# A change to a kernel

A Trainium2 kernel in Tile for eight cores. Each change is traced through the code before it is run; then its result is given, and at the end why.

## The inputs

From the reference program:

~~~python
kernel_name = 'mk_prb_d1_jaxref_r8_8176f8'
~~~

The reference program's inputs, by name, type and shape, before any split over the cores:

~~~text
L0_attn_h: bfloat16 [4, 512, 128]
L0_attn_Wq: bfloat16 [128, 1024]
L0_attn_Wk: bfloat16 [128, 1024]
L0_attn_Wv: bfloat16 [128, 1024]
L0_attn_Wo: bfloat16 [1024, 128]
L0_attn_gamma: bfloat16 [128]
L0_attn_beta: bfloat16 [128]
L0_ffn_router_w: bfloat16 [8, 128]
L0_ffn_gate_w: bfloat16 [8, 128, 256]
L0_ffn_gate_b: bfloat16 [8, 256]
L0_ffn_up_w: bfloat16 [8, 128, 256]
L0_ffn_up_b: bfloat16 [8, 256]
L0_ffn_down_w: bfloat16 [8, 256, 128]
L0_ffn_down_b: bfloat16 [8, 128]
~~~

## The kernel

This version passes the check below.

~~~python
import math
from concourse import bass, mybir
from concourse.libnrt import (
    PhysicalAddress,
    get_dma_mask_from_physical,
    logical_to_physical_core_id,
)
FP32 = mybir.dt.float32
BF16 = mybir.dt.bfloat16
U32 = mybir.dt.uint32
ACT = mybir.ActivationFunctionType
OP = mybir.AluOpType
AX = mybir.AxisListType
CORES = 8
P = 128
D = 128
NH = 8
DH = 64
TOK = 512
NE = 8
LN_EPS = 1e-5
WARM = 8
SUM_MAX = 2.0**60
SUM_MIN = 2.0**-60
MANUAL = {mybir.EngineType.PE, mybir.EngineType.DVE, mybir.EngineType.Activation}
SCALE = 1.0 / math.sqrt(DH)
def input_shard_spec():
    return {
        "L0_attn_h": (("core_a", "core_b"), None, None),
    }
def _peer(arm, rank):
    logical = arm.logical - arm.logical % CORES + rank
    phys = logical_to_physical_core_id(logical, arm.node_id_4, trn_type="TRN2")
    return PhysicalAddress.from_phys(phys), get_dma_mask_from_physical(arm.pa.phys, phys)
def kernel(tc, ins, outs):
    from contextlib import ExitStack
    nc = tc.nc
    h = ins["L0_attn_h"]
    out = outs[0]
    groups = [list(range(CORES))]
    with ExitStack() as ctx:
        cp = ctx.enter_context(tc.sbuf_pool(name="const", bufs=1))
        fp = ctx.enter_context(tc.sbuf_pool(name="fall", bufs=2))
        wp = ctx.enter_context(tc.sbuf_pool(name="work", bufs=3))
        dp = ctx.enter_context(tc.tile_pool(name="dram", bufs=1, space=bass.MemoryType.DRAM))
        big = ctx.enter_context(tc.psum_pool(name="big", bufs=3))
        sm = ctx.enter_context(tc.psum_pool(name="sm", bufs=2))
        x = cp.tile([P, 4, D], BF16, name="x")
        nc.sync.dma_start(
            out=x[:].rearrange("p (f n) d -> p f (n d)", n=2),
            in_=h[0, :, :].rearrange("(f p n) d -> p f (n d)", f=2, n=2),
        )
        wk = cp.tile([P, 512], BF16, name="wk")
        wq = cp.tile([P, 512], BF16, name="wq")
        wv = cp.tile([P, 512], BF16, name="wv")
        wo = cp.tile([P, 4, D], BF16, name="wo")
        hs = nc.sync.partition_id() % 2
        nc.sync.dma_start(out=wk[:], in_=ins["L0_attn_Wk"][:, bass.ds(hs * 512, 512)])
        nc.sync.dma_start(out=wq[:], in_=ins["L0_attn_Wq"][:, bass.ds(hs * 512, 512)])
        nc.sync.dma_start(out=wv[:], in_=ins["L0_attn_Wv"][:, bass.ds(hs * 512, 512)])
        rw = cp.tile([NE, D], BF16, name="rw")
        nc.sync.dma_start(out=rw[:], in_=ins["L0_ffn_router_w"][:, :])
        gw = cp.tile([P, NE, 256], BF16, name="gw")
        uw = cp.tile([P, NE, 256], BF16, name="uw")
        dw = cp.tile([P, NE, 2, D], BF16, name="dw")
        gb = cp.tile([P, NE, 2], BF16, name="gb")
        ub = cp.tile([P, NE, 256], BF16, name="ub")
        db = cp.tile([P, D], BF16, name="db")
        gam = cp.tile([P, D], BF16, name="gam")
        nc.sync.dma_start(out=wo[:], in_=ins["L0_attn_Wo"][bass.ds(hs * 512, 512), :].rearrange("(c p) d -> p c d", p=P))
        nc.sync.dma_start(out=gw[:], in_=ins["L0_ffn_gate_w"].rearrange("e d f -> d e f"))
        nc.sync.dma_start(out=uw[:], in_=ins["L0_ffn_up_w"].rearrange("e d f -> d e f"))
        with nc.allow_non_contiguous_dma(reason="bias columns"):
            nc.sync.dma_start(out=gb[:], in_=ins["L0_ffn_gate_b"].rearrange("e (p c) -> p e c", c=2))
        nc.sync.dma_start(out=dw[:], in_=ins["L0_ffn_down_w"].rearrange("e (p c) d -> p e c d", c=2))
        nc.sync.dma_start(out=gam[:], in_=ins["L0_attn_gamma"][:].partition_broadcast(P))
        nc.scalar.preload_act_table_set("natural_log_exp_and_others")
        ident = cp.tile([P, P], BF16, name="ident")
        nc.vector.memset(ident[:], 0.0)
        ones = cp.tile([P, TOK], BF16, name="ones")
        nc.vector.memset(ones[:], 1.0)
        eps = cp.tile([P, 1], FP32, name="eps")
        nc.vector.memset(eps[:], LN_EPS)
        mhalf = cp.tile([P, 2], FP32, name="mhalf")
        nc.vector.memset(mhalf[:], -0.5)
        identf = cp.tile([P, P], FP32, name="identf")
        halfid = cp.tile([P, P], BF16, name="halfid")
        nc.gpsimd.affine_select(
            out=ident[:], in_=ident[:], compare_op=OP.not_equal, fill=1.0, base=0,
            pattern=[[-1, P]], channel_multiplier=1,
        )
        nc.gpsimd.memset(ub[:].bitcast(FP32), 0.0)
        nc.gpsimd.memset(db[:], 0.0)
        nc.sync.dma_start(out=db[32:33, :], in_=ins["L0_attn_beta"][:].unsqueeze(0))
        nc.sync.dma_start(out=ub[0:1, :, :], in_=ins["L0_ffn_up_b"][:, :].unsqueeze(0))
        nc.sync.dma_start(out=db[0:NE, :], in_=ins["L0_ffn_down_b"][:, :])
        hp = nc.gpsimd.partition_id() % 2
        hv = nc.vector.partition_id() % 2
        vaug = cp.tile([P, 4, NH, DH + 1], BF16, name="vaug")
        iota = cp.tile([P, 2, NE], FP32, name="iota")
        recv = cp.tile([P, CORES, 2 * D], BF16, name="recv")
        prcv = cp.tile([P, 2 * D + 2], BF16, name="prcv")
        warm = big.tile([P, 2, TOK], FP32, name="big")
        for _ in range(WARM):
            nc.tensor.matmul(warm[:, 0, :], lhsT=ones[:, 0:P], rhs=ones[:], start=True, stop=True)
        st = cp.tile([P, 4, 6], FP32, name="st")
        mv = cp.tile([P, 4, 3], FP32, name="mv")
        xn = cp.tile([P, 4, D], BF16, name="xn")
        xnT = cp.tile([P, TOK], BF16, name="xnT")
        for hf in range(2):
            for t in (2 * hf, 2 * hf + 1):
                nc.vector.bn_stats(st[:, t, :], x[:, t, :])
                nc.vector.bn_aggr(mv[:, t, 0:2], st[:, t, :])
            ts = slice(2 * hf, 2 * hf + 2)
            nc.scalar.activation(mv[:, ts, 2], mv[:, ts, 1], ACT.Ln, bias=eps[:, 0:1])
            nc.scalar.activation(mv[:, ts, 2], mv[:, ts, 2], ACT.Exp, scale=-0.5)
        rwT = cp.tile([P, NE], BF16, name="rwT")
        xT = cp.tile([P, 256], BF16, name="xT")
        xo = cp.tile([P, 2, D], BF16, name="xo")
        nc.gpsimd.tensor_copy(xo[:], x[:, bass.ds(hp * 2, 2), :])
        with tc.manual_schedule(engines=MANUAL):
            for t in range(4):
                nc.vector.tensor_scalar(
                    xn[:, t, :], x[:, t, :], mv[:, t, 0:1], mv[:, t, 2:3], OP.subtract, OP.mult
                )
            for hf in range(2):
                pt = sm.tile([P, 256], BF16, name="sm")
                for k, t in enumerate((2 * hf, 2 * hf + 1)):
                    nc.tensor.transpose(pt[:, k * P : (k + 1) * P], xn[:, t, :], ident[:])
                if hf == 0:
                    nc.scalar.copy(xnT[:, hf * 256 : (hf + 1) * 256], pt[:])
                else:
                    nc.vector.tensor_copy(xnT[:, hf * 256 : (hf + 1) * 256], pt[:])
            prt = big.tile([P, 256 + NE], BF16, name="big")
            nc.tensor.transpose(prt[:, 256 : 256 + NE], rw[:], ident[0:NE, 0:NE])
            for t in range(2):
                nc.tensor.transpose(prt[:, t * P : (t + 1) * P], xo[:, t, :], ident[:])
            nc.vector.tensor_copy(rwT[:], prt[:, 256 : 256 + NE])
            nc.vector.tensor_copy(xT[:], prt[:, 0:256])
        mvo = cp.tile([P, 2, 3], FP32, name="mvo")
        xnTo = cp.tile([P, 256], BF16, name="xnTo")
        nc.gpsimd.tensor_copy(identf[:], ident[:])
        nc.gpsimd.tensor_scalar(halfid[:], ident[:], 0.5, None, OP.mult)
        nc.gpsimd.memset(vaug[:, :, :, DH : DH + 1], 1.0)
        for e in range(NE):
            nc.gpsimd.memset(iota[:, :, e], float(e))
        nc.gpsimd.tensor_copy(mvo[:], mv[:, bass.ds(hp * 2, 2), :])
        nc.gpsimd.tensor_copy(xnTo[:], xnT[:, bass.ds(hp * 256, 256)])
        nc.gpsimd.memset(recv[:].bitcast(FP32), 0.0)
        raw = cp.tile([P, 3, NE], FP32, name="raw")
        lg = cp.tile([P, 2, NE], FP32, name="lg")
        top = cp.tile([P, 2, 8], FP32, name="top")
        idx = cp.tile([P, 2, 8], U32, name="idx")
        idxf = cp.tile([P, 2, 2], FP32, name="idxf")
        ex = cp.tile([P, 2, NE], FP32, name="ex")
        zs = cp.tile([P, 2], FP32, name="zs")
        m0 = cp.tile([P, 2, NE], FP32, name="m0")
        m1 = cp.tile([P, 2, NE], FP32, name="m1")
        pe = cp.tile([P, 2, NE], FP32, name="pe")
        ss = cp.tile([P, 2], FP32, name="ss")
        peT = cp.tile([P, 256], BF16, name="peT")
        nc.gpsimd.memset(peT[:], 0.0)
        nc.gpsimd.memset(peT[32:33, :], 1.0)
        pdr = dp.tile([NE, 256], BF16, name="pdr")
        pbc = cp.tile([P, NE, 256], BF16, name="pbc")
        xnp = cp.tile([P, NE, 256], BF16, name="xnp")
        gbf = cp.tile([P, NE, 2], FP32, name="gbf")
        def bc(ap):
            return ap.unsqueeze(2).to_broadcast([P, 2, NE])
        def router_raw():
            pl = sm.tile([P, 3, NE], FP32, name="sm")
            nc.tensor.matmul(pl[:, 2, :], lhsT=ones[:, 0:P], rhs=rwT[:], start=True, stop=True)
            for t in range(2):
                nc.tensor.matmul(pl[:, t, :], lhsT=xT[:, t * P : (t + 1) * P], rhs=rwT[:], start=True, stop=True)
            nc.vector.tensor_copy(raw[:], pl[:])
        def router_top():
            nc.gpsimd.tensor_tensor(m0[:], raw[:, 2:3, :].to_broadcast([P, 2, NE]), bc(mvo[:, :, 0]), OP.mult)
            nc.gpsimd.tensor_tensor(lg[:], raw[:, 0:2, :], m0[:], OP.subtract)
            for t in range(2):
                nc.vector.max(top[:, t, :], lg[:, t, :])
            for t in range(2):
                nc.vector.max_index(idx[:, t, :], top[:, t, :], lg[:, t, :])
            nc.vector.tensor_copy(idxf[:], idx[:, :, 0:2])
            nc.vector.tensor_tensor(m0[:], iota[:], idxf[:, :, 0:1].to_broadcast([P, 2, NE]), OP.is_equal)
            nc.vector.tensor_tensor(m1[:], iota[:], idxf[:, :, 1:2].to_broadcast([P, 2, NE]), OP.is_equal)
            nc.gpsimd.tensor_tensor(lg[:], lg[:], bc(top[:, :, 0]), OP.subtract)
            nc.gpsimd.tensor_tensor(lg[:], lg[:], bc(mvo[:, :, 2]), OP.mult)
            nc.gpsimd.tensor_tensor(m0[:], m0[:], m1[:], OP.add)
        def router_exp():
            nc.scalar.activation(ex[:], lg[:], ACT.Exp)
        def router_probs():
            nc.gpsimd.tensor_tensor(pe[:], ex[:], m0[:], OP.mult)
            nc.vector.reduce_sum(zs[:], ex[:], axis=AX.X)
            nc.vector.reduce_sum(ss[:], pe[:], axis=AX.X)
            nc.vector.scalar_tensor_tensor(ss[:], zs[:], 1e-9, ss[:], OP.mult, OP.add)
            nc.vector.reciprocal(ss[:], ss[:])
            nc.gpsimd.tensor_tensor(pe[:], pe[:], bc(ss[:]), OP.mult)
        def router_spread():
            ppt = sm.tile([NE, 256], FP32, name="sm")
            for t in range(2):
                nc.tensor.transpose(ppt[:, t * P : (t + 1) * P], pe[:, t, :], identf[:])
            nc.vector.tensor_copy(peT[0:NE, :], ppt[:])
            nc.sync.dma_start(out=pdr[:], in_=peT[0:NE, :])
            for q in range(2):
                es = slice(q * 4, q * 4 + 4)
                nc.sync.dma_start(
                    out=pbc[:, es, :].rearrange("p e t -> p (e t)"),
                    in_=pdr[es, :].rearrange("e t -> (e t)").partition_broadcast(P),
                )
            nc.gpsimd.tensor_copy(gbf[:], gb[:])
            for e in range(NE):
                nc.gpsimd.tensor_tensor(xnp[:, e, :], xnTo[:], pbc[:, e, :], OP.mult)
        qT = cp.tile([P, 4, TOK], BF16, name="qT")
        kT = cp.tile([P, 4, TOK], BF16, name="kT")
        at = cp.tile([P, 4, NH * DH], BF16, name="at")
        atT = cp.tile([P, 4, TOK], BF16, name="atT")
        rinv = cp.tile([P, NH, 4], FP32, name="rinv")
        pts = [cp.tile([P, 4, 2, TOK], BF16, name=f"pt{c}") for c in range(4)]
        def qk0():
            quarter = []
            for i in range(4):
                if i < 2:
                    quarter.append(sm.tile([P, 256], FP32, name="sm")[:])
                else:
                    quarter.append(big.tile([P, 2, TOK], FP32, name="big")[:, 0, 0:256])
            for i in range(4):
                cols = slice((i % 2) * 256, (i % 2) * 256 + 256)
                w, dst = ((wq, qT), (wk, kT))[i // 2]
                nc.tensor.matmul(quarter[i], lhsT=w[:, 0:P], rhs=xnT[:, cols], start=True, stop=True)
                if i % 2 == 0:
                    nc.scalar.copy(dst[:, 0, cols], quarter[i])
                else:
                    nc.vector.tensor_copy(dst[:, 0, cols], quarter[i])
        def project(w, dst, c):
            pq = sm.tile([P, TOK], FP32, name="sm")
            nc.tensor.matmul(pq[:], lhsT=w[:, c * P : (c + 1) * P], rhs=xnT[:], start=True, stop=True)
            nc.vector.tensor_copy(dst[:, c, :], pq[:])
        def vproj(t):
            pv = sm.tile([P, TOK], FP32, name="sm")
            nc.tensor.matmul(pv[:], lhsT=xnT[:, t * P : (t + 1) * P], rhs=wv[:], start=True, stop=True)
            nc.vector.tensor_copy(vaug[:, t, :, 0:DH], pv[:].rearrange("p (n d) -> p n d", n=NH))
        def scores(c, jc):
            ps = big.tile([P, 2, TOK], FP32, name="big")
            for k in range(2):
                r = slice(k * DH, (k + 1) * DH)
                nc.tensor.matmul(
                    ps[:, k, :], lhsT=kT[r, c, jc * P : (jc + 1) * P], rhs=qT[r, c, :],
                    start=True, stop=True,
                )
            nc.scalar.activation(pts[c][:, jc, :, :], ps[:], ACT.Exp, scale=SCALE)
        def pvmul(n):
            c, k = divmod(n, 2)
            po = sm.tile([P, 4, DH + 1], FP32, name="sm")
            for it in range(4):
                for jc in range(4):
                    nc.tensor.matmul(
                        po[:, it, :], lhsT=pts[c][:, jc, k, it * P : (it + 1) * P], rhs=vaug[:, jc, n, :],
                        start=jc == 0, stop=jc == 3,
                    )
            nc.vector.reciprocal(rinv[:, n, :], po[:, :, DH])
            nc.vector.tensor_mul(
                at[:, :, n * DH : (n + 1) * DH], po[:, :, 0:DH],
                rinv[:, n, :].unsqueeze(2).to_broadcast([P, 4, DH]),
            )
        def turn(c):
            pa = sm.tile([P, TOK], BF16, name="sm")
            for it in range(4):
                nc.tensor.transpose(pa[:, it * P : (it + 1) * P], at[:, it, c * P : (c + 1) * P], ident[:])
            nc.vector.tensor_copy(atT[:, c, :], pa[:])
        hT = cp.tile([P, NE, 2, 256], BF16, name="hT")
        pgs = {}
        def gate_up(e):
            if e == NE - 1:
                pair = [big.tile([P, 2, 2, 256], FP32, name="big") for _ in range(2)]
                pg = [pair[0][:, 0, :, :], pair[1][:, 0, :, :]]
            else:
                both = big.tile([P, 2, 2, 256], FP32, name="big")
                pg = [both[:, 0, :, :], both[:, 1, :, :]]
            for c in range(2):
                nc.tensor.matmul(pg[0][:, c, :], lhsT=gw[:, e, c::2], rhs=xnTo[:], start=True, stop=True)
            for c in range(2):
                nc.tensor.matmul(pg[1][:, c, :], lhsT=uw[:, e, c::2], rhs=xnp[:, e, :], start=True, stop=False)
                nc.tensor.matmul(pg[1][:, c, :], lhsT=ub[:, e, c::2], rhs=pbc[:, e, :], start=False, stop=True)
            pgs[e] = pg
        def hidden(e):
            pg = pgs.pop(e)
            sg = wp.tile([P, 2, 256], BF16, name="sg")
            for c in range(2):
                nc.scalar.activation(sg[:, c, :], pg[0][:, c, :], ACT.Silu, bias=gbf[:, e, c : c + 1])
                if e == NE - 1:
                    nc.vector.tensor_mul(hT[:, e, c, :], pg[1][:, c, :], sg[:, c, :])
            if e < NE - 1:
                nc.vector.tensor_mul(hT[:, e, :, :], pg[1], sg[:])
        def down(e):
            for c in range(2):
                for t in range(2):
                    nc.tensor.matmul(
                        pd[:, t, :], lhsT=hT[:, e, c, t * P : (t + 1) * P], rhs=dw[:, e, c, :],
                        start=False, stop=(e == NE - 1 and t == 1 and c == 1),
                    )
        good = cp.tile([P, 2], BF16, name="good")
        ext = cp.tile([P, 2], FP32, name="ext")
        flag = cp.tile([1, 1], U32, name="flag")
        def check_sums():
            sums = rinv[:].rearrange("p n t -> p (n t)")
            nc.vector.tensor_reduce(ext[:, 0:1], sums, axis=AX.X, op=OP.max)
            nc.vector.tensor_reduce(ext[:, 1:2], sums, axis=AX.X, op=OP.min)
            nc.vector.tensor_scalar(ext[:, 0:1], ext[:, 0:1], 1.0 / SUM_MIN, None, OP.is_le)
            nc.vector.scalar_tensor_tensor(
                good[:], ext[:, 1:2].to_broadcast([P, 2]), 1.0 / SUM_MAX, ext[:, 0:1].to_broadcast([P, 2]),
                OP.is_ge, OP.mult,
            )
            pc = sm.tile([P, 2], FP32, name="sm")
            nc.tensor.matmul(pc[:], lhsT=ones[:, 0:P], rhs=good[:], start=True, stop=True)
            nc.vector.tensor_copy(psend[:, 2 * D : 2 * D + 2], pc[:])
        psend = cp.tile([P, 2 * D + 2], BF16, name="psend")
        y = cp.tile([P, 2, D], FP32, name="y")
        with tc.manual_schedule(engines=MANUAL | {mybir.EngineType.Pool}):
            qk0()
            project(wk, kT, 1)
            project(wq, qT, 1)
            scores(0, 0)
            scores(0, 1)
            router_raw()
            vproj(0)
            scores(0, 2)
            scores(0, 3)
            vproj(1)
            router_top()
            vproj(2)
            vproj(3)
            scores(1, 0)
            router_exp()
            scores(1, 1)
            project(wk, kT, 2)
            project(wq, qT, 2)
            router_probs()
            scores(1, 2)
            scores(1, 3)
            pvmul(0)
            pvmul(1)
            scores(2, 0)
            scores(2, 1)
            router_spread()
            project(wk, kT, 3)
            project(wq, qT, 3)
            scores(2, 2)
            scores(2, 3)
            turn(0)
            pvmul(2)
            pvmul(3)
            scores(3, 0)
            scores(3, 1)
            turn(1)
            pvmul(4)
            pvmul(5)
            scores(3, 2)
            scores(3, 3)
            turn(2)
            gate_up(0)
            gate_up(1)
            pvmul(6)
            pvmul(7)
            gate_up(2)
            turn(3)
            check_sums()
            pw = sm.tile([P, 4, D], FP32, name="sm")
            nc.tensor.matmul(
                pw[:].rearrange("p n d -> p (n d)"), lhsT=halfid[:], rhs=xn[:].rearrange("p n d -> p (n d)"),
                start=True, stop=False,
            )
            for c in range(4):
                for it in range(4):
                    nc.tensor.matmul(
                        pw[:, it, :], lhsT=atT[:, c, it * P : (it + 1) * P], rhs=wo[:, c, :],
                        start=False, stop=(c == 3 and it == 3),
                    )
            hidden(0)
            hidden(1)
            nc.vector.tensor_copy(
                psend[:, 0 : 2 * D].rearrange("p (n d) -> p n d", n=2), pw[:, bass.ds(2 - hv * 2, 2), :]
            )
        res = cp.tile([P, 2, D], BF16, name="res")
        st2 = cp.tile([P, 2, 6], FP32, name="st2")
        mv2 = cp.tile([P, 2, 2], FP32, name="mv2")
        rs2 = cp.tile([P, 2], FP32, name="rs2")
        def norm_stats():
            nc.vector.tensor_add(
                y[:], pw[:, bass.ds(hv * 2, 2), :], prcv[:, 0 : 2 * D].rearrange("p (n d) -> p n d", n=2)
            )
            nc.vector.tensor_tensor(flag[:], psend[0:1, 2 * D : 2 * D + 1], prcv[0:1, 2 * D : 2 * D + 1], OP.add)
            row_stats()
        def row_stats():
            for t in range(2):
                nc.vector.bn_stats(st2[:, t, :], y[:, t, :])
            for t in range(2):
                nc.vector.bn_aggr(mv2[:, t, :], st2[:, t, :])
            nc.gpsimd.tensor_scalar(rs2[:], mv2[:, :, 1], LN_EPS, None, OP.add)
            nc.gpsimd.tensor_tensor(rs2[:], rs2[:], mhalf[:], OP.pow)
        def norm_apply():
            for t in range(2):
                nc.gpsimd.tensor_scalar(
                    y[:, t, :], y[:, t, :], mv2[:, t, 0:1], rs2[:, t : t + 1], OP.subtract, OP.mult
                )
            nc.gpsimd.tensor_tensor(y[:], y[:], gam[:].unsqueeze(1).to_broadcast([P, 2, D]), OP.mult)
        def attention_with_max():
            nc.gpsimd.tensor_copy(y[:], xn[:, bass.ds(hp * 2, 2), :])
            with tc.For_i(0, 8 * P, P, hint_engines=()) as c:
                cs = bass.ds(c, P)
                fw = fp.tile([P, 4, P], BF16, name="fw")
                for i, w in enumerate(("L0_attn_Wk", "L0_attn_Wq", "L0_attn_Wv")):
                    nc.sync.dma_start(out=fw[:, i, :], in_=ins[w][:, cs])
                nc.sync.dma_start(out=fw[:, 3, :], in_=ins["L0_attn_Wo"][cs, :])
                fk = fp.tile([P, TOK], BF16, name="fk")
                fq = fp.tile([P, 256], BF16, name="fq")
                fv = fp.tile([P, 4, P], BF16, name="fv")
                fa = fp.tile([P, 2, P], BF16, name="fa")
                pk = big.tile([P, 2, TOK], FP32, name="big")
                nc.tensor.matmul(pk[:, 0, :], lhsT=fw[:, 0, :], rhs=xnT[:], start=True, stop=True)
                nc.vector.tensor_copy(fk[:], pk[:, 0, :])
                nc.tensor.matmul(pk[:, 1, 0:256], lhsT=fw[:, 1, :], rhs=xnTo[:], start=True, stop=True)
                nc.vector.tensor_copy(fq[:], pk[:, 1, 0:256])
                pv = big.tile([P, 4, P], FP32, name="big")
                for t in range(4):
                    nc.tensor.matmul(
                        pv[:, t, :], lhsT=xnT[:, t * P : (t + 1) * P], rhs=fw[:, 2, :], start=True, stop=True
                    )
                nc.vector.tensor_copy(fv[:], pv[:])
                for k in range(2):
                    r = slice(k * DH, (k + 1) * DH)
                    for t in range(2):
                        ps = big.tile([P, TOK], FP32, name="big")
                        nc.tensor.matmul(
                            ps[:], lhsT=fq[r, t * P : (t + 1) * P], rhs=fk[r, :], start=True, stop=True
                        )
                        fm = fp.tile([P, 3], FP32, name="fm")
                        nc.vector.tensor_reduce(fm[:, 0:1], ps[:], axis=AX.X, op=OP.max)
                        nc.vector.tensor_scalar(fm[:, 1:2], fm[:, 0:1], -SCALE, None, OP.mult)
                        fe = fp.tile([P, TOK], BF16, name="fe")
                        nc.scalar.activation(
                            fe[:], ps[:], ACT.Exp, bias=fm[:, 1:2], scale=SCALE, accum_out=fm[:, 2:3]
                        )
                        nc.vector.reciprocal(fm[:, 2:3], fm[:, 2:3])
                        pt = big.tile([P, 4, P], BF16, name="big")
                        for j in range(4):
                            nc.tensor.transpose(pt[:, j, :], fe[:, j * P : (j + 1) * P], ident[:])
                        ft = fp.tile([P, 4, P], BF16, name="ft")
                        nc.vector.tensor_copy(ft[:], pt[:])
                        po = big.tile([P, DH], FP32, name="big")
                        for j in range(4):
                            nc.tensor.matmul(po[:], lhsT=ft[:, j, :], rhs=fv[:, j, r], start=j == 0, stop=j == 3)
                        nc.vector.tensor_scalar(fa[:, t, r], po[:], fm[:, 2:3], None, OP.mult)
                for t in range(2):
                    pt = big.tile([P, P], BF16, name="big")
                    nc.tensor.transpose(pt[:], fa[:, t, :], ident[:])
                    ft = fp.tile([P, P], BF16, name="ft")
                    nc.vector.tensor_copy(ft[:], pt[:])
                    po = big.tile([P, D], FP32, name="big")
                    nc.tensor.matmul(po[:], lhsT=ft[:], rhs=fw[:, 3, :], start=True, stop=True)
                    nc.vector.tensor_add(y[:, t, :], y[:, t, :], po[:])
            row_stats()
            norm_apply()
        with tc.collective(replica_groups=groups, shared_outs=[prcv[:], recv[:]], sems=3) as cc:
            s_pair, s_near, s_far = cc.sems
            for arm in tc.SwitchCoreId([mybir.EngineType.Pool], n=512):
                rank = arm.logical % CORES
                pa_, mask = _peer(arm, rank ^ 1)
                cc.remote_dma(
                    prcv[:], psend[:], remote_sem=s_pair, pid=pa_.pnc, routing_id=pa_.rid, dma_engine_mask=mask
                )
            cc.wait_inc(s_pair, 16, acquire=[prcv[:]])
            pd = sm.tile([P, 2, D], FP32, name="sm")
            with tc.manual_schedule(engines=MANUAL):
                for t in range(2):
                    nc.tensor.matmul(pd[:, t, :], lhsT=ident[:], rhs=xo[:, t, :], start=t == 0, stop=False)
                    nc.tensor.matmul(pd[:, t, :], lhsT=peT[:, t * P : (t + 1) * P], rhs=db[:], start=False, stop=False)
                gate_up(3)
                down(0)
                hidden(2)
                gate_up(4)
                down(1)
                norm_stats()
                for e in range(3, NE):
                    hidden(e)
                    if e + 2 < NE:
                        gate_up(e + 2)
                    down(e - 1)
                    if e == 3:
                        norm_apply()
                    if e == 5:
                        safe = nc.values_load(flag[0:1, 0:1], min_val=0, max_val=2 * P)
            with tc.If(safe < 2 * P, preferred_fallthrough_block=False):
                attention_with_max()
            with tc.manual_schedule(engines=MANUAL):
                down(NE - 1)
                nc.vector.tensor_add(res[:], y[:], pd[:])
            for arm in tc.SwitchCoreId([mybir.EngineType.Pool], n=512):
                rank = arm.logical % CORES
                if rank == 0:
                    cc.wait_inc(s_near, 16 * 3, acquire=[recv[:, 1:4, :]])
                    cc.wait_inc(s_far, 8 * 4, acquire=[recv[:, 4:8, :]])
                else:
                    pa_, mask = _peer(arm, 0)
                    cc.remote_dma(
                        recv[:, rank, :], res[:].rearrange("p n d -> p (n d)"), remote_sem=s_near if rank < 4 else s_far,
                        pid=pa_.pnc, routing_id=pa_.rid, dma_engine_mask=mask,
                    )
        rows = out[:, :, :].flatten_outer_dims().rearrange("(r p n) d -> p r (n d)", p=P, n=2)
        nc.scalar.dma_start(out=rows[:, 0, :], in_=res[:].rearrange("p n d -> p (n d)"))
        nc.sync.dma_start(out=rows[:, 1:4, :], in_=recv[:, 1:4, :])
        nc.scalar.dma_start(out=rows[:, 4:8, :], in_=recv[:, 4:8, :])
~~~

## The check

Each version is built for the chip and then run in the instruction-level simulator with its race detector on. The run must end, and the outputs must be finite and agree with the reference within bounds. A version can fail by a data race, a semaphore race, a deadlock, NaN or inf, wrong values, a read of memory that it has not written, or a refusal by the build. The simulator fills memory that was never written with NaN and refuses most reads of bytes that still belong to an earlier tile. Tile gives a tile its slot at its first write; tiles of one tag take their slots in the order in which the code first writes them, while other ready work may be reordered; a deadlock over slots is found when the kernel is built. The race detector takes semaphore waits and drains, with what follows from them, as order. Queue order serves between TensorE's matmuls and transposes, except in the row-tile case below; on another engine it does not order a compute instruction's write after an earlier compute instruction's read, whatever the distance. It also counts as data races, when nothing orders them, two engines on one PSUM bank and 32-partition quadrant, reads included; two matmuls from different row tiles of one tiling mode into one bank and quadrant; and two Pool instructions in which different Q7 cores both read or both write the same 16 partitions, the cores being counted from each operand's start partition. A wait on an engine's compute instruction covers its earlier compute instructions. Most reads of SBUF or PSUM bytes last written under another tensor's name are refused, padding included.

## Change 1, to the kernel above

~~~diff
--- before.py
+++ after.py
@@ -84,7 +84,6 @@
         mhalf = cp.tile([P, 2], FP32, name="mhalf")
         nc.vector.memset(mhalf[:], -0.5)
         identf = cp.tile([P, P], FP32, name="identf")
-        halfid = cp.tile([P, P], BF16, name="halfid")
         nc.gpsimd.affine_select(
             out=ident[:], in_=ident[:], compare_op=OP.not_equal, fill=1.0, base=0,
             pattern=[[-1, P]], channel_multiplier=1,
@@ -140,7 +139,6 @@
         mvo = cp.tile([P, 2, 3], FP32, name="mvo")
         xnTo = cp.tile([P, 256], BF16, name="xnTo")
         nc.gpsimd.tensor_copy(identf[:], ident[:])
-        nc.gpsimd.tensor_scalar(halfid[:], ident[:], 0.5, None, OP.mult)
         nc.gpsimd.memset(vaug[:, :, :, DH : DH + 1], 1.0)
         for e in range(NE):
             nc.gpsimd.memset(iota[:, :, e], float(e))
@@ -310,6 +308,7 @@
                 good[:], ext[:, 1:2].to_broadcast([P, 2]), 1.0 / SUM_MAX, ext[:, 0:1].to_broadcast([P, 2]),
                 OP.is_ge, OP.mult,
             )
+        def count_sums():
             pc = sm.tile([P, 2], FP32, name="sm")
             nc.tensor.matmul(pc[:], lhsT=ones[:, 0:P], rhs=good[:], start=True, stop=True)
             nc.vector.tensor_copy(psend[:, 2 * D : 2 * D + 2], pc[:])
@@ -348,37 +347,35 @@
             scores(2, 3)
             turn(0)
             pvmul(2)
-            pvmul(3)
             scores(3, 0)
             scores(3, 1)
-            turn(1)
+            pvmul(3)
             pvmul(4)
-            pvmul(5)
             scores(3, 2)
             scores(3, 3)
+            turn(1)
+            pvmul(5)
             turn(2)
             gate_up(0)
             gate_up(1)
             pvmul(6)
             pvmul(7)
             gate_up(2)
+            check_sums()
             turn(3)
-            check_sums()
+            count_sums()
             pw = sm.tile([P, 4, D], FP32, name="sm")
-            nc.tensor.matmul(
-                pw[:].rearrange("p n d -> p (n d)"), lhsT=halfid[:], rhs=xn[:].rearrange("p n d -> p (n d)"),
-                start=True, stop=False,
-            )
             for c in range(4):
                 for it in range(4):
                     nc.tensor.matmul(
                         pw[:, it, :], lhsT=atT[:, c, it * P : (it + 1) * P], rhs=wo[:, c, :],
-                        start=False, stop=(c == 3 and it == 3),
+                        start=(c == 0 and it == 0), stop=(c == 3 and it == 3),
                     )
             hidden(0)
             hidden(1)
-            nc.vector.tensor_copy(
-                psend[:, 0 : 2 * D].rearrange("p (n d) -> p n d", n=2), pw[:, bass.ds(2 - hv * 2, 2), :]
+            nc.vector.tensor_add(
+                psend[:, 0 : 2 * D].rearrange("p (n d) -> p n d", n=2),
+                pw[:, bass.ds(2 - hv * 2, 2), :], xn[:, bass.ds(2 - hv * 2, 2), :],
             )
         res = cp.tile([P, 2, D], BF16, name="res")
         st2 = cp.tile([P, 2, 6], FP32, name="st2")
@@ -399,7 +396,7 @@
             nc.gpsimd.tensor_tensor(rs2[:], rs2[:], mhalf[:], OP.pow)
         def norm_apply():
             for t in range(2):
-                nc.gpsimd.tensor_scalar(
+                nc.vector.tensor_scalar(
                     y[:, t, :], y[:, t, :], mv2[:, t, 0:1], rs2[:, t : t + 1], OP.subtract, OP.mult
                 )
             nc.gpsimd.tensor_tensor(y[:], y[:], gam[:].unsqueeze(1).to_broadcast([P, 2, D]), OP.mult)
@@ -415,12 +412,13 @@
                 fq = fp.tile([P, 256], BF16, name="fq")
                 fv = fp.tile([P, 4, P], BF16, name="fv")
                 fa = fp.tile([P, 2, P], BF16, name="fa")
-                pk = big.tile([P, 2, TOK], FP32, name="big")
-                nc.tensor.matmul(pk[:, 0, :], lhsT=fw[:, 0, :], rhs=xnT[:], start=True, stop=True)
-                nc.vector.tensor_copy(fk[:], pk[:, 0, :])
-                nc.tensor.matmul(pk[:, 1, 0:256], lhsT=fw[:, 1, :], rhs=xnTo[:], start=True, stop=True)
-                nc.vector.tensor_copy(fq[:], pk[:, 1, 0:256])
-                pv = big.tile([P, 4, P], FP32, name="big")
+                pk = sm.tile([P, TOK], FP32, name="sm")
+                nc.tensor.matmul(pk[:], lhsT=fw[:, 0, :], rhs=xnT[:], start=True, stop=True)
+                nc.vector.tensor_copy(fk[:], pk[:])
+                pq = sm.tile([P, 256], FP32, name="sm")
+                nc.tensor.matmul(pq[:], lhsT=fw[:, 1, :], rhs=xnTo[:], start=True, stop=True)
+                nc.vector.tensor_copy(fq[:], pq[:])
+                pv = sm.tile([P, 4, P], FP32, name="sm")
                 for t in range(4):
                     nc.tensor.matmul(
                         pv[:, t, :], lhsT=xnT[:, t * P : (t + 1) * P], rhs=fw[:, 2, :], start=True, stop=True
@@ -429,7 +427,7 @@
                 for k in range(2):
                     r = slice(k * DH, (k + 1) * DH)
                     for t in range(2):
-                        ps = big.tile([P, TOK], FP32, name="big")
+                        ps = sm.tile([P, TOK], FP32, name="sm")
                         nc.tensor.matmul(
                             ps[:], lhsT=fq[r, t * P : (t + 1) * P], rhs=fk[r, :], start=True, stop=True
                         )
@@ -441,21 +439,21 @@
                             fe[:], ps[:], ACT.Exp, bias=fm[:, 1:2], scale=SCALE, accum_out=fm[:, 2:3]
                         )
                         nc.vector.reciprocal(fm[:, 2:3], fm[:, 2:3])
-                        pt = big.tile([P, 4, P], BF16, name="big")
+                        pt = sm.tile([P, 4, P], BF16, name="sm")
                         for j in range(4):
                             nc.tensor.transpose(pt[:, j, :], fe[:, j * P : (j + 1) * P], ident[:])
                         ft = fp.tile([P, 4, P], BF16, name="ft")
                         nc.vector.tensor_copy(ft[:], pt[:])
-                        po = big.tile([P, DH], FP32, name="big")
+                        po = sm.tile([P, DH], FP32, name="sm")
                         for j in range(4):
                             nc.tensor.matmul(po[:], lhsT=ft[:, j, :], rhs=fv[:, j, r], start=j == 0, stop=j == 3)
                         nc.vector.tensor_scalar(fa[:, t, r], po[:], fm[:, 2:3], None, OP.mult)
                 for t in range(2):
-                    pt = big.tile([P, P], BF16, name="big")
+                    pt = sm.tile([P, P], BF16, name="sm")
                     nc.tensor.transpose(pt[:], fa[:, t, :], ident[:])
                     ft = fp.tile([P, P], BF16, name="ft")
                     nc.vector.tensor_copy(ft[:], pt[:])
-                    po = big.tile([P, D], FP32, name="big")
+                    po = sm.tile([P, D], FP32, name="sm")
                     nc.tensor.matmul(po[:], lhsT=ft[:], rhs=fw[:, 3, :], start=True, stop=True)
                     nc.vector.tensor_add(y[:, t, :], y[:, t, :], po[:])
             row_stats()
@@ -480,19 +478,25 @@
                 gate_up(4)
                 down(1)
                 norm_stats()
-                for e in range(3, NE):
-                    hidden(e)
-                    if e + 2 < NE:
-                        gate_up(e + 2)
-                    down(e - 1)
-                    if e == 3:
-                        norm_apply()
-                    if e == 5:
-                        safe = nc.values_load(flag[0:1, 0:1], min_val=0, max_val=2 * P)
+                hidden(3)
+                gate_up(5)
+                down(2)
+                hidden(4)
+                norm_apply()
+                gate_up(6)
+                down(3)
+                safe = nc.values_load(flag[0:1, 0:1], min_val=0, max_val=2 * P)
+                hidden(5)
+                gate_up(7)
+                down(4)
             with tc.If(safe < 2 * P, preferred_fallthrough_block=False):
                 attention_with_max()
             with tc.manual_schedule(engines=MANUAL):
-                down(NE - 1)
+                hidden(6)
+                down(5)
+                hidden(7)
+                down(6)
+                down(7)
                 nc.vector.tensor_add(res[:], y[:], pd[:])
             for arm in tc.SwitchCoreId([mybir.EngineType.Pool], n=512):
                 rank = arm.logical % CORES
~~~

### Trace

1. Hunks in order.
 - `halfid` and its Pool `tensor_scalar` are removed.
 - `check_sums` is split. The `pc` matmul and copy (tag sm) move to `count_sums`.
 - `pvmul(3)`, `turn(1)` and `pvmul(5)` are reordered around the scores, and `check_sums` moves before `turn(3)`.
 - `pw` loses its residual matmul, and its first Wo matmul gets start=True.
 - The `psend` write becomes an add of `pw` and `xn` slices.
 - `norm_apply` subtracts and multiplies on Vector instead of Pool.
 - The fallback's PSUM tiles move from tag big to tag sm, and `pk` is split into `pk` and `pq`.
 - The expert loop is unrolled. `values_load` moves earlier, and `hidden(6)`, `down(5)`, `hidden(7)` and `down(6)` move behind the If.

2. Does any use of `halfid` remain? Its only reader was the removed `pw` matmul. The Pool instructions on either side touch `identf` and `vaug`, and neither relied on it. No wait depended on its result alone.

3. Do the reordered heads still have their inputs? `pvmul(3)` has c=1, k=1 and reads `pts[1]`, whose four exps come from scores(1,0..3), all earlier. `pvmul(4)` reads `pts[2]`, filled by scores(2,3) earlier. `turn(1)` reads `at` columns 128:256, heads 2 and 3, and both pvmuls precede it. `turn(2)` needs heads 4 and 5, and `pvmul(5)` stands directly before it. `turn(3)` follows `pvmul(7)`. Every producer precedes its consumer in the manual order of PE, DVE and ACT.

4. Slots of sm in that block (two). Each pvmul's `po` is read by the reciprocal and the multiply placed right after it, and each `pa` by one copy. `check_sums()` before `turn(3)` uses no PSUM: it reads `rinv` for all eight heads, complete after `pvmul(7)`. Then come `pa` (turn 3), `pc`, `pw`. `pw` takes the slot of `pa`, whose reader is the atT copy, and that copy precedes the `pc` copy on DVE. No cycle forms.

5. Does `pw` accumulate correctly? It is 4*128*4 = 2048 bytes, exactly one bank. At c=0, it=0, start=True clears the bits of the whole bank on all four quadrants and writes columns 0..127. At c=0, it=1, start=False meets clear bits and overwrites; it=2 and it=3 do the same. At c=1 all bits are set, so each adds. At c=3, it=3 the group ends. The Trainium skill's PSUM page states this idiom for disjoint columns in one bank. No later start falls in this bank while `pw` lives.

6. Is the residual counted once? Before, each core held 0.5*xn in all rows, and own plus peer made 1.0. Now the sender adds whole `xn[:, bass.ds(2 - hv * 2, 2), :]` to the peer's rows, while the core's own `pw[:, bass.ds(hv * 2, 2), :]` has none. For hv=0 the core sends tiles 2 and 3, and its peer (hv=1) adds its own tiles 2 and 3. The sum is pw_own + pw_peer + xn. The two pair cores load the same `x`, so `xn` agrees. Rounding to bf16 now acts on xn+pw rather than 0.5*xn+pw: a slightly larger relative error of the same bf16 order. The operands are one PSUM input and one SBUF input at partition 0, with the output in SBUF: legal.

7. `psend` columns 256:258 come from `count_sums` and columns 0:256 from the add, so all 258 are written before the remote DMA. `good` is written in `check_sums` and read by the matmul in `count_sums`: present.

8. `norm_apply` on DVE: `y` is written in place with the same pattern, with scalars `mv2` and `rs2`, fp32 pointer scalars of one dtype. The write of `y` follows a bn_stats read of `y` on the same engine. Is that ordered? bn_stats feeds bn_aggr, Pool waits on `mv2`, and DVE waits on Pool's `rs2`, which covers the earlier read. The Pool multiply by `gam` reads `y` behind a DVE wait. Could DVE block in a circle? Pool's two `rs2` operations need only bn_aggr, placed earlier in `norm_stats`; DVE waits at a point after `hidden(4)`. The chain runs one way. In the fallback, bn_aggr rewrites `mv2` after DVE tensor_scalar read it; Pool's gam multiply waits for those, the Pool copy into `y` follows, and DVE's add waits on `y`. That too is ordered.

9. Slots of big (three) in the expert phase. After `hidden(0)` and `hidden(1)`, expert 2 is live. gate_up(3): 2,3. hidden(2), gate_up(4): 3,4. hidden(3), gate_up(5): 4,5. hidden(4), gate_up(6): 5,6. hidden(5), gate_up(7): 6 plus two for 7, three in all. All three stay live through the If, because `hidden(6)` and `hidden(7)` stand behind it. A fallback tile of tag big would wait for ever here; the diff has moved every one of them to sm, and a look through pk, pq, pv, ps, pt, po and the tail pt, po finds no `big.tile` left.

10. Does sm suffice in the fallback? `pd` lives across the If until `res`. `pw` is last read by the add in `norm_stats`, before the If, so one slot is free. First trip: `pk` matmul, copy to `fk`, freed; `pq`, copy to `fq`, freed; `pv` (2048 bytes), copy to `fv`, freed. Then for k=0, t=0: `ps` is read by the reduce and by Exp; `pt` transposes `fe`, which needs Exp finished, so `ps` is past its last reader; `po` needs `ft`, so `pt` is done; `po` is read by the tensor_scalar. The next `ps` waits for that. A middle pass (k=1, t=0) is alike, and the tail pt/po pairs are sequential. No tile's last reader needs a later sm tile, so one slot works on every trip; trip 8 ends with `po` read into `y`. Sizes are at most 2048 bytes, one bank.

11. Do fallback matmuls with start=True disturb `pd` or the live gate tiles? The clear reaches only its own bank. `pd` holds a different sm slot and the gate tiles hold the six big banks. 6+2 = 8 banks, unchanged.

12. Is `safe` sound? `flag` is written in `norm_stats`, well before `values_load`, and `safe` is bound before the If. Nothing the load needs is placed behind it.

13. After the If: `hidden(6)` writes `hT` 6, `down(5)` reads `hT` 5 from `hidden(5)` before the If, then `hidden(7)`, `down(6)`, `down(7)`. Counting downs: 0,1,2,3,4 before and 5,6,7 after, each once. `stop` falls at e=7. Silu now runs after a block that may run Exp. The Trainium skill says the back end places table loads per block, so the set is reloaded where needed.

14. Weighing: no fault found. The riskiest new access is the fallback's sm chain beside a live `pd`, closed by `nc.vector.tensor_copy(fk[:], pk[:])` and its like freeing each tile before the next, with `pw` released in `norm_stats`. The next risk is the tile lifetimes held across the If. The forecast is a pass.

Verdict before the run: it passes the check (chance of passing: 84 in 100).

### Result

The version deadlocked.

~~~text
concourse.bass_interp.DeadlockException: Deadlock detected!
Tile sm_1284 (needed by I-1266, BassTileConditionalBlock from kernel.py::492) is waiting for a slot of tag 'sm' (without tag= or offset=, a tile's tag is its name) of pool 'sm' (bufs=2); only 1 of that tag's slots is held (by sm_1161), but this control-flow block can't start until as many are free as its body uses.
If the tiles on a line above must be live at the same time, raise bufs= for their tag or give some of them another tag.
Core 0, ins I-1426, InstTensorTensor from kernel.py::500 deadlocked waiting for instruction I-1402, InstTensorTensor from kernel.py::402 to complete in instruction I-1426
Core 0, ins I-1426, InstTensorTensor from kernel.py::500 deadlocked waiting for instruction I-1400, InstTensorScalarPtr from kernel.py::399 to complete in instruction I-1426
Core 0, ins I-1426, InstTensorTensor from kernel.py::500 deadlocked waiting for instruction I-1401, InstTensorScalarPtr from kernel.py::399 to complete in instruction I-1426
Core 0, ins I-1428, BassTileSwitchBlock from kernel.py::501 deadlocked waiting for instruction I-1426, InstTensorTensor from kernel.py::500 to complete in instruction I-1428
Core 0, ins I-2005, InstDMACopy from kernel.py::513 deadlocked waiting for instruction I-1426, InstTensorTensor from kernel.py::500 to complete in instruction I-2005
Core 0, ins I-2006, InstDMACopy from kernel.py::514 deadlocked waiting for instruction I-1973, InstRemoteWaitInc from kernel.py::504 to complete in instruction I-2006
Core 0, ins I-2006, InstDMACopy from kernel.py::514 deadlocked waiting for instruction I-1948, InstRemoteWaitInc from kernel.py::504 to complete in instruction I-2006
Core 0, ins I-2006, InstDMACopy from kernels/t
~~~

## Trying a fix

The message says that the conditional block I-1266 waits for tag sm: of bufs=2 one slot is held, by sm_1161, and the block starts only when as many are free as its body uses. The holder is likely `pd`, first written before `tc.If` and read by the final `tensor_add`. The change moved every fallback tile from big to sm, so the body allocates several sm tiles per trip and needs both slots. Waiting for each reader inside the body cannot help before the block starts. The lines about I-1426 and I-1428 follow; the last line is cut. Big cannot serve: experts 6 and 7 hold its three slots. This repair makes the body use one sm slot, so one tile per trip serves every product.

~~~diff
--- before.py
+++ after.py
@@ -416,17 +416,16 @@
                 nc.tensor.matmul(pk[:], lhsT=fw[:, 0, :], rhs=xnT[:], start=True, stop=True)
                 nc.vector.tensor_copy(fk[:], pk[:])
-                pq = sm.tile([P, 256], FP32, name="sm")
-                nc.tensor.matmul(pq[:], lhsT=fw[:, 1, :], rhs=xnTo[:], start=True, stop=True)
-                nc.vector.tensor_copy(fq[:], pq[:])
-                pv = sm.tile([P, 4, P], FP32, name="sm")
+                nc.tensor.matmul(pk[:, 0:256], lhsT=fw[:, 1, :], rhs=xnTo[:], start=True, stop=True)
+                nc.vector.tensor_copy(fq[:], pk[:, 0:256])
+                pv = pk[:].rearrange("p (n d) -> p n d", n=4)
                 for t in range(4):
                     nc.tensor.matmul(
                         pv[:, t, :], lhsT=xnT[:, t * P : (t + 1) * P], rhs=fw[:, 2, :], start=True, stop=True
                     )
-                nc.vector.tensor_copy(fv[:], pv[:])
+                nc.vector.tensor_copy(fv[:], pv)
                 for k in range(2):
                     r = slice(k * DH, (k + 1) * DH)
                     for t in range(2):
-                        ps = sm.tile([P, TOK], FP32, name="sm")
+                        ps = pk
                         nc.tensor.matmul(
                             ps[:], lhsT=fq[r, t * P : (t + 1) * P], rhs=fk[r, :], start=True, stop=True
@@ -440,21 +439,21 @@
                         )
                         nc.vector.reciprocal(fm[:, 2:3], fm[:, 2:3])
-                        pt = sm.tile([P, 4, P], BF16, name="sm")
                         for j in range(4):
-                            nc.tensor.transpose(pt[:, j, :], fe[:, j * P : (j + 1) * P], ident[:])
+                            nc.tensor.matmul(
+                                pv[:, j, :], lhsT=fe[:, j * P : (j + 1) * P], rhs=ident[:], start=True, stop=True
+                            )
                         ft = fp.tile([P, 4, P], BF16, name="ft")
-                        nc.vector.tensor_copy(ft[:], pt[:])
-                        po = sm.tile([P, DH], FP32, name="sm")
+                        nc.vector.tensor_copy(ft[:], pv)
                         for j in range(4):
-                            nc.tensor.matmul(po[:], lhsT=ft[:, j, :], rhs=fv[:, j, r], start=j == 0, stop=j == 3)
-                        nc.vector.tensor_scalar(fa[:, t, r], po[:], fm[:, 2:3], None, OP.mult)
+                            nc.tensor.matmul(
+                                pk[:, 0:DH], lhsT=ft[:, j, :], rhs=fv[:, j, r], start=j == 0, stop=j == 3
+                            )
+                        nc.vector.tensor_scalar(fa[:, t, r], pk[:, 0:DH], fm[:, 2:3], None, OP.mult)
                 for t in range(2):
-                    pt = sm.tile([P, P], BF16, name="sm")
-                    nc.tensor.transpose(pt[:], fa[:, t, :], ident[:])
+                    nc.tensor.matmul(pk[:, 0:P], lhsT=fa[:, t, :], rhs=ident[:], start=True, stop=True)
                     ft = fp.tile([P, P], BF16, name="ft")
-                    nc.vector.tensor_copy(ft[:], pt[:])
-                    po = sm.tile([P, D], FP32, name="sm")
-                    nc.tensor.matmul(po[:], lhsT=ft[:], rhs=fw[:, 3, :], start=True, stop=True)
-                    nc.vector.tensor_add(y[:, t, :], y[:, t, :], po[:])
+                    nc.vector.tensor_copy(ft[:], pk[:, 0:P])
+                    nc.tensor.matmul(pk[:, 0:D], lhsT=ft[:], rhs=fw[:, 3, :], start=True, stop=True)
+                    nc.vector.tensor_add(y[:, t, :], y[:, t, :], pk[:, 0:D])
             row_stats()
             norm_apply()
~~~

The body now allocates one sm tile per trip, `pk`, one bank of 2048 bytes, so `pd` and `pk` fill the two slots. Each rewrite waits for the previous reader of the same tile. Transposes become identity matmuls in fp32, exact for bf16 values. Every accumulation group closes before the next start clears the bank. The remaining risks are how the block counts slots for a loop and a fault that the deadlock hid in the moved experts or `norm_apply`. Chance of passing: 80 in 100.

The patched version passed the check.

The run confirms that one sm tile per trip meets the block's demand beside the held slot, and that the moved experts hid no second fault the check finds; the patched version was not run on a chip. The patch cures the fault for the check. It gives up the separate fallback tiles and replaces the body's two `nc.tensor.transpose` calls, which stand in loops, with matmuls against `ident`. No printed result shows that the body was executed, so its identity matmuls are not proven.

## Why change 1 failed

A conditional block is scheduled as one unit. Here, as the message puts it, the block can't start until as many of its tag's slots are free as its body uses, whatever order the tiles inside would follow. With one of two slots free and the block still waiting, the body's claim was two. The tile held across the block is released only behind it, so the wait is a circle.

In the passing kernel the body's PSUM tiles carried tag big. `hidden(7)`, the last reader of expert 7's two tiles, stood before the If, and `down(7)` behind it reads no big tile. So no big tile was live across the block, and all three slots could be free at its start.

On a chip. The build stops while the instructions are being ordered, so no program exists and nothing reaches a chip.

The trace in hindsight. Step 10 went wrong. "No tile's last reader needs a later sm tile, so one slot works on every trip" assumed that slots are handed out inside the If tile by tile, as in straight code. The printed code showed the exposure: `sm` has `bufs=2`, `pd` is live across the If, and the body has eight separate `sm.tile` calls. Lifetimes alone did not give the number that the block claims; that the margin was a single slot could be read off.

Step 9 correctly saw that tag big was full, with three tiles live across the If; whether sm could take the fallback's tiles was left to step 10. Step 11's bank count stands. Step 14 named this very chain as the riskiest access and closed it with the copy to `fk`, which frees a tile but does not lower the block's demand at entry. The patched version keeps the chain of step 10 but writes it all into `pk`, the body's only sm tile, which the one free slot can hold.

To carry over. When tiles in an If or loop body move to another tag, subtract the slots held across the block from that tag's `bufs` and compare the rest with what the whole body claims at entry; on a tag with more than one slot, a sequential chain of separate tiles should not be counted as one slot.
